# A change to a kernel

A Trainium2 kernel in raw Bass. Each change is traced through the code before it is run; then its result is given, and at the end why.

## The inputs

From the reference program:

~~~python
kernel_name = 'mk_conv_preact_d2_conv_nchw128_r2_3a5c0e'
~~~

The reference program's inputs, by name, type and shape:

~~~text
x: float32 [8, 64, 80, 80]
L0_conv_w_off: float32 [18, 64, 3, 3]
L0_conv_b_off: float32 [18]
L0_conv_w_conv: float32 [64, 64, 3, 3]
L0_conv_b_conv: float32 [64]
L1_conv_gamma: float32 [64]
L1_conv_beta: float32 [64]
L1_conv_w1: float32 [128, 64]
L1_conv_b1: float32 [128]
L1_conv_w2: float32 [64, 128]
L1_conv_b2: float32 [64]
~~~

## The kernel

This version passes the check below. Parts that the changes do not touch are left out, as marked.

~~~python
import itertools
from contextlib import ExitStack
import numpy as np
import concourse.bass as bass
from concourse import mybir
F32 = mybir.dt.float32
BF16 = mybir.dt.bfloat16
F16 = mybir.dt.float16
I32 = mybir.dt.int32
ALU = mybir.AluOpType
ACT = mybir.ActivationFunctionType
AX = mybir.AxisListType
N_IMG, C, H, W = 8, 64, 80, 80
PAIRS = N_IMG // 2
PX = H * W
P = 2 * C
# ... lines 17 to 19 left out
WP = W + 2
HP = H + 2
BAND = 8
BANDS = H // BAND
LAST = PAIRS * BANDS
BPX = BAND * W
TILES = BPX // 128
NT = BANDS * TILES
ROWS = 4
# ... lines 29 to 32 left out
IMG_ENTRIES = W + PX
X0 = W + 1
SEG = 16
SPR = W // SEG
SLOTS = P // SEG
NSEG = H * SPR
AHEAD = 64
MAGIC = 12582912.0
STAT = 400
PIECES = 4
PIECE = PX // PIECES
PART = 4
LN_SHIFT = 2.0 ** 30
XBUFS = PAIRS
RING = 3
HALF_NT = NT // 2
ZRING = 3
# ... lines 50 to 57 left out
def constants():
# ... lines 59 to 65 left out
    for j in range(4):
        for dy in range(3):
            for part in (0, C):
                sel[part + PART * (3 * j + dy):part + PART * (3 * j + dy) + 3, dy, j] = 1.0
# ... lines 70 to 86 left out
    first = h[:, None] * W + np.arange(SPR) * SEG
    put("place", np.stack([first, 0 * first, first, first % W], 2).reshape(H, -1))
# ... lines 89 to 92 left out
    j = np.arange(GEN)
    put("lower", np.tile((j[None, :] < j[:, None]).reshape(1, -1) * 1.0, (P, 1)))
    return c
class Chain:
    def __init__(self, eng, sem):
        self.eng, self.sem, self.n = eng, sem, 0
    def link(self, ins):
        ins.then_inc(self.sem, 1)
        self.n += 1
        self.eng.wait_ge(self.sem, self.n)
A_LEAD, D_LAG = 12, 14
NORM_IN_SLOT = {-3: 1, BANDS - 3: 2, 2 * BANDS - 3: 3}
STATS_SLOT = {-8: (1, 0, 3), -7: (1, 3, 6), -6: (1, 6, 10), -5: (1, 10, 13), -4: (1, 13, 16), 3: (2, 0, 4), 4: (2, 4, 8), 5: (2, 8, 12), 6: (2, 12, 16), 13: (3, 0, 4), 14: (3, 4, 8), 15: (3, 8, 12), 16: (3, 12, 16)}
LOAD_SLOT = {2: 1, 3: BANDS}
FIRST_SLOT, END_SLOT = -14, 63
NORM_STEPS = ((12, 13), (22, 23), (32, 33), (41, 42))
MAPS_STEPS = ((24, 25, 26, 27, 28, 29), (34, 35, 36, 37, 38, 39), (44, 45, 46, 47, 48, 49), (55, 57, 58, 60, 61, 62))
SPECIAL_STEPS = ((30, 31, 32, 33, 34), (41, 42, 44, 45, 46), (50, 51, 53, 55, 56))
TAIL = 26
FFN_SLOT = {40: 26, 41: 27, 42: 28, 44: 29, 45: 30, 47: 31, 49: 32, 51: 33, 54: 34, 55: 35, 57: 36, 58: 37, 60: 38, 61: 39}
LIST = 2560
SHIFTS = [3 + 3 * (b % ZRING == 0 and b > 0) + 3 * (b % ZRING == ZRING - 1) + (b == 0) + (b == BANDS - 1) for b in range(BANDS)]
WHOLE = 2 * BANDS
ZFULL = 3000
# ... lines 117 to 122 stand in the diff
    i = s + A_LEAD
    return (i,) if 0 <= i < LAST else ()
def offset_bands(s):
    i = s + A_LEAD - 2
    if s < 3:
        return {0: (9,), 1: (10,), 2: (11, 12)}.get(s, (i - 1,) if i > 0 else ())
    return (i,) if i < LAST else ()
def pair_at(steps, s, step=0):
    return next((q for q, slots in enumerate(steps) if slots[step] == s), None)
def sums_bands(s):
    return (s - D_LAG,) if D_LAG <= s < D_LAG + LAST else ()
def difference_bands(s):
    i = s + 1 - D_LAG
    if s < LAST - 1:
        return (i,) if i >= 0 else ()
    return tuple(k for k in ((i, i + 1) if s == LAST - 1 else (i + 1,)) if k < LAST)
def ffn_bands(s):
    if s < LAST:
        return sums_bands(s)
    return (FFN_SLOT[s],) if s in FFN_SLOT else ()
def inside_all(i):
    return i if 0 <= i < LAST else None
def program(nc, x_d, x_rows_d, w_off_d, b_off_d, w_conv_d, b_conv_d, gamma_d, beta_d, w1_d, b1_d, w2_d, b2_d, const_d, tables, sums, kmap_d, list_i_d, list_f_d, out_d):
    with ExitStack() as ctx:
        def sb(name, shape, dt=F32):
            return ctx.enter_context(nc.sbuf_tensor(name, shape, dt))
        def sem(name):
            return ctx.enter_context(nc.semaphore(name))
# ... lines 151 to 155 left out
        selz_h = sb("selz_h", [P, 12], F16)
        b_off_raw = sb("b_off_raw", [P, 2 * TAPS])
        conv_lhs = sb("conv_lhs", [P, 2, TAPS, C], F16)
        conv_scale = sb("conv_scale", [P, 4])
        ident_h = sb("ident_h", [P, P], F16)
# ... lines 161 to 168 left out
        x_all = sb("x_all", [P, X0 + PAIRS * PX + 2 * W])
        xb = [x_all[:, q * PX:(q + 1) * PX + X0 + 2 * W] for q in range(PAIRS)]
# ... lines 171 to 176 left out
        zband = sb("zband", [P, 2, BAND, WP], F16)
        zmoved = sb("zmoved", [P, (ZRING * BAND + 2) * W], F16)
        zeros_h = sb("zeros_h", [P, W], F16)
# ... lines 180 to 183 left out
        wsplit = sb("wsplit", [P, TILES, 2, 2, C], F16)
        wring = sb("wring", [P, 2, RING * BAND + 2, WP], F16)
        xd = sb("xd", [P, 42, 42])
        up = sb("up", [P, BAND, 42])
        hsum = sb("hsum", [P, BAND * (W // 2)])
        s_band = sb("s_band", [P, BPX], BF16)
        q_band = sb("q_band", [P, BPX], BF16)
        raw = xb[PAIRS - 1]
# ... lines 192 to 201 left out
        zfull = raw[:, ZFULL:ZFULL + HP * W // 2].bitcast(F16)
# ... lines 203 to 219 left out
        place = sb("place", [H, SPR, 4], F16)
# ... lines 221 to 237 left out
        below = sb("below", [H, 2, W])
        agg1 = sb("agg1", [P, P])
        agg0 = sb("agg0", [P, P])
        x_sp = sb("x_sp", [P, P])
        hid_sp = sb("hid_sp", [P, 2, P])
        y_sp = sb("y_sp", [P, P])
        gat_w = gat[:].rearrange("p u t i c -> p (u t i c)")
        tok_w = tok[:].rearrange("p u t i c -> p (u t i c)")
        wrep_w = wrep[:].rearrange("p j i c -> p (j i c)")
        smalls = (wrep_w[0:H], wrep_w[0:H], gat_w[0:H, 0:2 * NSEG], zmoved[0:H, :].bitcast(F32))
        hots = [t.bitcast(F16)[:, 0:SPR * NSEG].rearrange("p (s n) -> p s n", n=NSEG)
                for t in (prod[0:H].rearrange("p j w -> p (j w)"), prod[0:H].rearrange("p j w -> p (j w)"),
                          gat_w[0:H, 2 * NSEG:2 * NSEG + SPR * NSEG // 2], tok_w[0:H])]
        all_maps = [t[:, 0:6 * W].rearrange("p (k i w) -> p k i w", k=3, i=2) for t in smalls]
        flags = [t[:, 6 * W:10 * W].rearrange("p (k i w) -> p k i w", k=2, i=2) for t in smalls]
        list_f = [t[0:4, 0:NSEG] for t in smalls]
        list_i = [t[0:4, NSEG:2 * NSEG].bitcast(I32) for t in smalls]
        split_w = wsplit[:].rearrange("p t i a c -> p (t i a c)").bitcast(BF16)
        s_tail, q_tail = split_w[:, 0:BPX], split_w[:, BPX:2 * BPX]
        m_tail = tok_w[0:96, 0:BPX]
        d_tail = gat_w[:, 4 * BPX:6 * BPX].rearrange("p (u n) -> p u n", u=2)
        e_tail = wring[:].rearrange("p i h w -> p (i h w)").bitcast(F32)[:, 0:2 * BPX].rearrange("p (u n) -> p u n", u=2)
        hid_w = hid[:].rearrange("p k i n -> p (k i n)")
        spread_in, spread_out = hid_w[:, 0:2 * P], hid_w[:, 2 * P:4 * P]
# ... lines 262 to 270 stand in the diff
            return d_band[:, 1] if i < TWO_BUFFERS and i % 2 else g_band[:, :]
        def sums_bank(i):
            return CONV if i < TWO_BUFFERS and i % 2 else TWO
        def difference_of(i):
            return d_tail[:, i % 2] if i >= TAIL + 2 and i % 4 < 2 else d_band[:, i % 2]
        def features_of(i):
            return (s_tail, q_tail) if i >= TAIL and i % 2 else (s_band[:, :], q_band[:, :])
        def sums_of(i):
            return m_tail if i >= TAIL and i % 2 else m_band[:, :]
        def in_tail(i):
            return i >= 30 and i % 4 > 1
        def y_of(i):
            return e_tail[:, i % 2] if in_tail(i) else e_band[:, i % 2]
        def y_stored(i):
            sem = (y_tail if in_tail(i) else y_out)[i % 2]
            return sem, sum(in_tail(k) == in_tail(i) for k in range(i % 2, i, 2))
        lists = gat[0:1].rearrange("p u t i c -> p (u t i c)").rearrange("p (a n) -> p a n", a=2).bitcast(I32)
        def windows(dy):
            return bass.AP(patch[:].tensor, patch[:, 0, dy, 0:1].offset,
                           [list(patch[:].ap[0]), [1, 3], [3 * (SEG + 2), SLOTS], [1, SEG]])
        def split_pixels(t):
            return t.rearrange("p j (s w) -> p j s w", s=SLOTS)
        def band_of(buf, b):
            return buf[:, X0 + b * BPX:X0 + (b + 1) * BPX]
        def chunk_of(buf, b, k):
            return buf[:, X0 + (2 * b + k) * CPX:X0 + (2 * b + k + 1) * CPX]
        ps = ctx.enter_context(nc.psum_tensor("ps", [P, 8, 512], F32))
        flat = ps[:, :, :].rearrange("p b n -> p (b n)")
        TURN, CONV, TWO, FFN, SMALL = 0, 2, 4, 6, 7
        c_in = sem("c_in"); w_off_in = sem("w_off_in"); w_in = sem("w_in")
        setup_dve = sem("setup_dve"); setup_pe = sem("setup_pe"); off_ok = sem("off_ok"); spread_ok = sem("spread_ok"); ws_ok = sem("ws_ok"); shifts_ok = sem("shifts_ok"); ready = sem("ready")
        pool_zero = sem("pool_zero"); table_zero = sem("table_zero")
        x_in = [[sem(f"x_in{j}{k}") for k in range(PIECES)] for j in range(XBUFS)]
        dve = sem("dve"); act_own = sem("act_own")
        grp_in = sem("grp_in"); grp_out = sem("grp_out"); grp_in_a = sem("grp_in_a"); grp_out_a = sem("grp_out_a")
        ln_in = sem("ln_in"); ln_out = sem("ln_out"); ln_in_a = sem("ln_in_a"); ln_out_a = sem("ln_out_a")
        norm_a = sem("norm_a"); norm_b = sem("norm_b"); gain_ok = sem("gain_ok"); gain_ps = sem("gain_ps"); bias_ok = sem("bias_ok")
        g_ok = sem("g_ok")
        z_ps = sem("z_ps"); z_high = sem("z_high"); z_sb = sem("z_sb")
        t_ps = sem("t_ps"); tok_ok = sem("tok_ok")
        tok_out = [sem(f"tok_out{k}") for k in range(2)]
        z_shift = [sem(f"z_shift{k}") for k in range(2)]
        z_first_in = [sem(f"z_first_in{k}") for k in range(BANDS)]
        off_ps = sem("off_ps"); pos_ok = sem("pos_ok"); idx_ok = sem("idx_ok")
        gat_in = [sem(f"gat_in{k}") for k in range(2)]
        corners_ok = sem("corners_ok"); high_ok = sem("high_ok"); wtok_ok = sem("wtok_ok")
        w_ps = sem("w_ps"); w_sb = sem("w_sb")
        conv_ps = sem("conv_ps"); x1_ok = sem("x1_ok")
        d_ok = sem("d_ok"); pool_own = sem("pool_own"); xd_ok = sem("xd_ok"); feat_ok = sem("feat_ok"); e_ok = sem("e_ok")
        m_ps = sem("m_ps"); m_sb = sem("m_sb")
        m_out = [sem(f"m_out{k}") for k in range(2)]
        maps_in = sem("maps_in")
        sm_pe = sem("sm_pe"); sm_dve = sem("sm_dve")
        lst_ok = sem("lst_ok"); kmap_ok = sem("kmap_ok"); kmap_out = sem("kmap_out"); counts_in = sem("counts_in")
        r_act = sem("r_act"); r_dve = sem("r_dve"); r_pe = sem("r_pe"); r_own = sem("r_own"); ln_r = sem("ln_r"); cur_ok = sem("cur_ok")
        list_out = sem("list_out"); list_in = sem("list_in"); place_in = sem("place_in")
        r_done = sem("r_done"); y_fix = sem("y_fix"); pair_done = sem("pair_done")
        h_ps = sem("h_ps"); h_sb = sem("h_sb"); f_ps = sem("f_ps")
        y_ok = sem("y_ok")
        y_tail = [sem(f"y_tail{k}") for k in range(2)]
        y_out = [sem(f"y_out{k}") for k in range(2)]
        def hidden_bank(i, k):
            return TURN if i >= TAIL and k else TWO
        def map_bank(q):
            return CONV if q == PAIRS - 1 else SMALL
        block = ctx.enter_context(nc.Block())
        def pair_rows(q, u):
            return BANDS // 2 * (q + 1)
        @block.sync
        def _(sp):
            sp.dma_start(cst[:, :], const_d).then_inc(c_in, 16)
            def load_x_piece(q, k):
                sp.dma_start(xb[q][:, X0 + k * PIECE:X0 + (k + 1) * PIECE], x_d[q][:, k * PIECE:(k + 1) * PIECE])\
# ... lines 344 to 361 left out
            sp.dma_start(b_off_raw[:, :], b_off_d.rearrange("(a n) -> a n", a=1).broadcast_to([P, 2 * TAPS])).then_inc(w_in, 16)
            sp.wait_ge(pool_zero, 6)
            def zero_rows_out():
                for d in (list_i_d.bitcast(F32), list_f_d):
                    sp.dma_start(d.rearrange("o a (p c) -> (o a p) c", c=C), zero_rows[:, :]).then_inc(list_out, 16)
                for q in range(1, PAIRS):
                    for im in range(2):
                        a = im * IMG_ENTRIES
                        sp.dma_start(tables[q][a:a + W, 0:C], zero_rows[:, :]).then_inc(table_zero, 16)
                        sp.dma_start(tables[q][a + PX:a + PX + W, C:2 * C], zero_rows[:, :]).then_inc(table_zero, 16)
            def store_tokens(i):
                q, b = divmod(i, BANDS)
                sp.wait_ge(tok_ok, AHEAD + i - BANDS + 1)
                for im in range(2):
                    for dy in range(2):
                        first = im * IMG_ENTRIES + W - dy * W + b * BPX
                        sp.dma_start(tables[q][first:first + BPX, dy * C:(dy + 1) * C].rearrange("(t p) c -> p t c", p=P),
                                     tokens_of(i).rearrange("p (t i c) -> p t i c", t=TILES, i=2)[:, :, im, :]).then_inc(tok_out[i % 2], 16)
            def shift_taps(i):
                b, u = i % BANDS, i % 2
                at = 1 + BAND * (b % ZRING)
                if i < WHOLE:
                    sp.wait_ge(z_sb, AHEAD + i + 1)
                    if i >= BANDS:
                        sp.wait_ge(off_ps, AHEAD + BANDS)
                    for dx in range(2 if i < BANDS else 3):
                        sp.dma_start(zfull[dx:P - 16:PART, (1 + b * BAND) * W:(1 + (b + 1) * BAND) * W].rearrange("p (h w) -> p h w", w=W),
                                     zband_of(i)[dx:P - 16:PART, :, dx:dx + W]).then_inc(z_first_in[i] if i < BANDS else z_shift[u], 16)
                    return
                copies = [(at, 0, BAND)]
                if b % ZRING == 0 and b > 0:
                    copies.append((1 + BAND * ZRING, 0, 1))
                if b % ZRING == ZRING - 1:
                    copies.append((0, BAND - 1, 1))
                sp.wait_ge(z_sb, AHEAD + i + 1)
                sp.wait_ge(off_ps, AHEAD + (i if b == 0 else i - 1))
                for to, first, rows in copies:
                    for dx in range(3):
                        sp.dma_start(zmoved[dx:P - 16:PART, to * W:(to + rows) * W].rearrange("p (h w) -> p h w", w=W),
                                     zband_of(i)[dx:P - 16:PART, first:first + rows, dx:dx + W]).then_inc(z_shift[u], 16)
                if b == 0:
                    sp.dma_start(zmoved[0:P - 16, 0:W], zeros_h[0:P - 16, :]).then_inc(z_shift[u], 16)
                if b == BANDS - 1:
                    sp.dma_start(zmoved[0:P - 16, (at + BAND) * W:(at + BAND + 1) * W], zeros_h[0:P - 16, :]).then_inc(z_shift[u], 16)
            def store_sums(i):
                q, b = divmod(i, BANDS)
                sp.wait_ge(m_sb, AHEAD + 2 * i + 2)
                if b == 0 and q:
                    sp.wait_ge(maps_in, 16 * 4 * q)
                for k in (2, 1, 0):
                    sp.dma_start(sums[k][:, b * BPX:(b + 1) * BPX], sums_of(i)[32 * k:32 * k + 2, :]).then_inc(m_out[i % 2], 16)
            def store_y(i):
                q, b = divmod(i, BANDS)
                u = i % 2
                sp.wait_ge(y_ok, AHEAD + 2 * i + 2)
# ... lines 417 to 463 left out
                              .then_inc(place_in, 16)
                        sp.dma_start(counts_b[slot * SEG:(slot + 1) * SEG, :], kmap_d[bass.ds(at, SEG), :]).then_inc(counts_in, 16)
            def map_steps(s):
                q = pair_at(MAPS_STEPS, s)
                if q is not None:
                    load_maps(q)
                q = pair_at(MAPS_STEPS, s, 3)
                if q is not None:
                    store_counts(q)
                q = pair_at(MAPS_STEPS, s, 5)
                if q is not None:
                    if q < PAIRS - 1:
                        load_counts(q)
                    store_list(q)
            for s in range(FIRST_SLOT, LAST):
                a = table_bands(s)
                if s == BANDS - A_LEAD:
                    zero_rows_out()
                if s == 1:
                    for k in range(BANDS):
                        sp.wait_ge(z_first_in[k], 16 * 3)
                if s == BANDS:
                    sp.wait_ge(ready, 3)
# ... lines 487 to 492 stand in the diff
                    shift_taps(a[0] - 1)
                for i in a:
                    if i >= BANDS:
                        store_tokens(i)
                for m in sums_bands(s):
                    store_sums(m)
                    store_y(m)
                for i in a:
                    if i < WHOLE or i % BANDS > 0:
                        shift_taps(i)
                if pair_at(SPECIAL_STEPS, s, 4) is not None:
                    store_special(pair_at(SPECIAL_STEPS, s, 4))
            for s in range(LAST, END_SLOT):
                if s > LAST:
                    for i in sums_bands(s - 1):
                        store_sums(i)
                map_steps(s)
                if s > LAST:
                    for i in ffn_bands(s - 1):
                        store_y(i)
                if pair_at(SPECIAL_STEPS, s, 4) is not None:
                    store_special(pair_at(SPECIAL_STEPS, s, 4))
            all_lists()
        @block.gpsimd
        def _(pool):
            for counter in (d_ok, z_ps, t_ps, wtok_ok, z_sb, z_high, tok_ok, w_sb, w_ps, x1_ok, m_ps, m_sb, feat_ok, h_sb, f_ps, y_ok, e_ok,
                            r_done, conv_ps, off_ps, *tok_out, *m_out, *z_shift, *y_out, *y_tail):
# ... lines 520 to 522 left out
            nc.gpsimd.memset(zband[:], 0.0).then_inc(pool_zero, 1)
            nc.gpsimd.memset(z_first[:, :, :, 0:WP:WP - 1].rearrange("p b h w -> p (b h) w"), 0.0).then_inc(pool_zero, 1)
# ... lines 525 to 528 left out
            nc.gpsimd.memset(x_all[:, 0:X0], 0.0).then_inc(pool_zero, 1)
            nc.gpsimd.memset(x_all[:, X0 + PAIRS * PX:], 0.0).then_inc(pool_zero, 1)
            for k in range(PIECES):
                pool.dma_start(xb[1][:, X0 + k * PIECE:X0 + (k + 1) * PIECE], x_d[1][:, k * PIECE:(k + 1) * PIECE]).then_inc(x_in[1][k], 16)
            own = Chain(pool, pool_own)
            def downsample(i):
# ... lines 535 to 537 left out
                img = band_of(xb[q], b).rearrange("p (n b) -> p n b", b=2)
                own.link(nc.gpsimd.tensor_tensor(hsum[:, :], img[:, :, 0], img[:, :, 1], ALU.add))
                hs = hsum[:, :].rearrange("p (h a w) -> p h a w", a=2, w=W // 2)
                rows = xd[:, b * (BAND // 2) + 1:(b + 1) * (BAND // 2) + 1, :]
# ... lines 542 to 574 left out
        def _(act):
# ... lines 576 to 581 left out
                own.link(nc.scalar.activation(mid, src, ACT.Ln))
                nc.scalar.activation(dst, mid, ACT.Exp, scale=-0.5).then_inc(taken, 1)
            def normalised(i):
                q, b = divmod(i, BANDS)
                act.wait_ge(norm_a, q + 1)
                before = i - 1 if i < TWO_BUFFERS else i
                act.wait_ge(z_ps, AHEAD + before)
                if i >= TWO_BUFFERS:
                    act.wait_ge(t_ps, AHEAD + i - BANDS)
                nc.scalar.activation(normal_of(i), band_of(xb[q], b), ACT.Identity,
                                     bias=sa[:, 8:9], scale=sa[:, 7:8]).then_inc(g_ok, 1)
            def tokens(i):
                act.wait_ge(t_ps, AHEAD + i - BANDS + 1)
                act.wait_ge(tok_out[i % 2], AHEAD + 16 * 4 * ((i - BANDS) // 2))
                nc.scalar.activation(tokens_of(i), flat[:, TURN * 512:TURN * 512 + BPX],
                                     ACT.Copy).then_inc(tok_ok, 1)
            def shift_tap(i):
                act.wait_ge(pool_zero, 5)
                act.wait_ge(z_sb, AHEAD + i + 1)
                act.dma_start(zfull[2:P - 16:PART, (1 + i * BAND) * W:(1 + (i + 1) * BAND) * W].rearrange("p (h w) -> p h w", w=W),
                              zband_of(i)[2:P - 16:PART, :, 2:2 + W]).then_inc(z_first_in[i], 16)
            def spread_scales():
                act.wait_ge(spread_ok, 2)
                nc.scalar.activation(spread_out, ps[:, SMALL, 0:2 * P], ACT.Copy).then_inc(spread_ok, 1)
# ... lines 606 to 612 stand in the diff
                        ins = nc.scalar.activation(shifts[:, t, im, :], shift_of[:, im, :], ACT.Identity, scale=wsum[:, at:at + 1])
# ... lines 614 to 620 stand in the diff
                                     ACT.Copy).then_inc(z_high, 1)
            def high_part(n):
                u = n % 2
                act.wait_ge(corners_ok, n + 1)
                act.wait_ge(w_ps, AHEAD + n)
                nc.scalar.activation(wsplit[:, :, :, 0, :].rearrange("p t i c -> p (t i) c"),
                                     gat[:, u].rearrange("p t i (k c) -> p (t i) k c", k=2)[:, :, 0, 0:C],
                                     ACT.Copy).then_inc(high_ok, 1)
            def to_ring(n):
                b, at = n % BANDS, 1 + BAND * (n % RING)
                if n == 0:
                    act.wait_ge(pool_zero, 7)
                act.wait_ge(w_ps, AHEAD + n + 1)
                act.wait_ge(conv_ps, AHEAD + 2 * (n - 2))
                act.wait_ge(w_sb, AHEAD + n)
                image = flat[:, TURN * 512:TURN * 512 + BPX].bitcast(F16).rearrange("p (i h w) -> p i h w", i=2, w=W)
                if n % RING == 0 and b > 0:
                    nc.scalar.activation(wring[:, :, 0, 1:1 + W], wring[:, :, RING * BAND, 1:1 + W], ACT.Copy)
                    nc.scalar.activation(wring[:, :, RING * BAND + 1, 1:1 + W], image[:, :, 0, :], ACT.Copy)
                nc.scalar.activation(wring[:, :, at:at + BAND, 1:1 + W], image, ACT.Copy).then_inc(w_sb, 1)
            def features(i):
                q, b = divmod(i, BANDS)
                u, sv = i % 2, svs[:, q % 2]
                src = band_of(xb[q], b)
                act.wait_ge(norm_b, q + 1)
                act.wait_ge(x1_ok, AHEAD + i + 1)
# ... lines 647 to 674 left out
            def own_term(i):
# ... lines 676 to 683 left out
                nc.scalar.activation(y_of(i), band_of(xb[q], b), ACT.Identity,
                                     bias=sv[:, 24:25], scale=sv[:, 23:24]).then_inc(e_ok, 1)
            def patches(batch, at, scale, bias):
                for slot in range(SLOTS):
                    ins = nc.scalar.activation(patch[:, slot], x_all[:, bass.ds(at[slot] + X0 - W - 1, 3 * W)].rearrange(
                        "p (r w) -> p r w", w=W)[:, :, 0:SEG + 2], ACT.Identity, bias=bias, scale=scale)
                ins.then_inc(r_act, 1)
                for slot in range(SLOTS):
                    nc.scalar.activation(x_sp[:, slot * SEG:(slot + 1) * SEG], x_all[:, bass.ds(at[slot] + X0, SEG)],
# ... lines 693 to 737 left out
                    norm_seeds(batch)
                    exponents(batch)
                    relu_special(batch)
                    act.wait_ge(r_done, i + (AHEAD + PAIRS))
                    act.wait_ge(lst_ok, PAIRS)
                    for slot in range(SLOTS):
                        act.dma_start(out_d[:, bass.ds(at[slot], SEG)], y_sp[:, slot * SEG:(slot + 1) * SEG]).then_inc(y_fix, 16)
            def seed(q, k):
                sv = svs[:, q % 2]
                a, b = ((4, 6), (11, 12))[k]
                rsqrt_seed(sv[:, a:a + 1], sv[:, 5:6], sv[:, b:b + 1], ln_in, ln_out, 2 * q + k + 1)
            def special_squares(s):
                q = pair_at(SPECIAL_STEPS, s)
                if q is not None:
                    act.wait_ge(list_out, 16 * 2 * (q + 2))
                    squares(q)
            rsqrt_seed(sa[:, 4:5], sa[:, 5:6], sa[:, 6:7], ln_in_a, ln_out_a, 1)
            for s in range(FIRST_SLOT, LAST):
                n, a, a1 = inside_all(s), table_bands(s), table_bands(s + 1)
                norm, norm_in = pair_at(NORM_STEPS, s), NORM_IN_SLOT.get(s)
                for m in sums_bands(s):
                    relu(m, 0)
                    pixel_sums(m, 0)
# ... lines 761 to 770 stand in the diff
                    relu_special(pair_at(SPECIAL_STEPS, s, 3))
                for i in a1:
                    if i < BANDS:
                        normalised(i)
                for i in a:
                    if i >= BANDS:
                        tokens(i)
                    elif i > 0:
                        shift_tap(i - 1)
                if s == SPREAD_SLOT:
# ... lines 781 to 786 stand in the diff
                    seed(norm, 0)
                if norm_in is not None:
                    rsqrt_seed(sa[:, 4:5], sa[:, 5:6], sa[:, 6:7], ln_in_a, ln_out_a, norm_in + 1)
                for i in a:
                    partial_sums(i)
                if n is not None:
                    to_ring(n)
                if pair_at(SPECIAL_STEPS, s, 1) is not None:
                    exponents(pair_at(SPECIAL_STEPS, s, 1))
                if norm is not None:
                    seed(norm, 1)
                for i in sums_bands(s + 1):
                    features(i)
                for i in ffn_bands(s + 1):
                    own_term(i)
                for i in a1:
                    if i == BANDS:
                        normalised(i)
                        normalised(i + 1)
                    if i >= TWO_BUFFERS:
                        normalised(i)
                if pair_at(MAPS_STEPS, s, 5) is not None:
                    first_patches(pair_at(MAPS_STEPS, s, 5))
            for s in range(LAST, END_SLOT):
                f, norm = ffn_bands(s), pair_at(NORM_STEPS, s)
                if pair_at(SPECIAL_STEPS, s, 3) is not None:
                    relu_special(pair_at(SPECIAL_STEPS, s, 3))
                if s == LAST:
                    for k in range(2):
                        relu(TAIL, k)
                        pixel_sums(TAIL, k)
                else:
                    for i in sums_bands(s - 1):
                        if i > TAIL:
                            tail_sums(i)
                    if norm is not None:
                        seed(norm, 0)
                    for m in f:
                        relu(m, 0)
                        relu(m, 1)
                special_squares(s)
                if pair_at(SPECIAL_STEPS, s, 1) is not None:
                    norm_seeds(pair_at(SPECIAL_STEPS, s, 1))
                if norm is not None:
                    seed(norm, 1)
                for i in sums_bands(s + 1):
                    features(i)
                for i in ffn_bands(s + 1):
# ... lines 835 to 842 left out
        def _(v):
# ... lines 844 to 851 left out
            def next_stats(q, first, end):
                for n in range(first, end):
                    v.wait_ge(x_in[q][(n * STAT) // PIECE], 16)
                    ins = nc.vector.bn_stats(stats_a[:, n * 6:(n + 1) * 6], xb[q][:, X0 + n * STAT:X0 + (n + 1) * STAT])
                if end == 16:
# ... lines 857 to 877 left out
            def setup_offsets():
# ... lines 879 to 881 left out
                for im in range(2):
                    a = slice(im * C, (im + 1) * C)
                    for part in range(2):
                        columns = off_lhs[a, part * C:part * C + 12 * PART].rearrange("p (j a b) -> p j a b", j=4, b=PART)
# ... lines 886 to 929 left out
            def low_sums(i):
                v.wait_ge(z_high, AHEAD + i + 1)
                low = zband_of(i)[C:P, :, 1:1 + W].rearrange("p (k r) w -> p k r w", k=2)
                nc.vector.tensor_tensor(low, ps[C:P, sums_bank(i):sums_bank(i) + 2, 0:CPX].rearrange("p k (r w) -> p k r w", w=W), low,
                                        ALU.subtract).then_inc(z_sb, 1)
            def positions(i):
                b = i % BANDS
                t0 = b % (BANDS // 2) * TILES
                v.wait_ge(off_ps, AHEAD + i + 1)
                offs = ps[:, FFN, 0:4 * TILES].rearrange("p (t i o) -> p t i o", i=2, o=2)
                for im in range(2):
                    ins = nc.vector.scalar_tensor_tensor(
                        out=pos[:, 2 * t0:2 * (t0 + TILES), :].rearrange("p (t i) o -> p t i o", i=2)[:, :, im], in0=offs[:, :, im],
                        scalar=1.0 / TAPS, in1=grid_b[:, b * TILES:(b + 1) * TILES, :], op0=ALU.mult, op1=ALU.add)
                ins.then_inc(pos_ok, 1)
                v.wait_ge(pos_ok, i + 1)
            def indices(q, half):
# ... lines 947 to 961 left out
                for dx in range(2):
                    for dy in range(2):
                        ins = nc.vector.tensor_tensor(wgt[:, 2 * t0:2 * (t0 + HALF_NT), 2 * dx + dy], tent[:, dx, :, 0], tent[:, dy, :, 1],
                                                      ALU.mult)
                        if dx + dy < 2:
# ... lines 967 to 982 left out
            def add_rows(n):
# ... lines 984 to 992 left out
                ins.then_inc(corners_ok, 1)
# ... lines 994 to 999 left out
            def residual(n):
# ... lines 1001 to 1004 left out
                xs = band_of(xb[q % XBUFS], b).rearrange("p (k n) -> p k n", k=2)
                nc.vector.scalar_tensor_tensor(out=xs, in0=ps[:, CONV:CONV + 2, 0:CPX], scalar=conv_scale[:, 2:3], in1=xs,
                                               op0=ALU.mult, op1=ALU.add).then_inc(x1_ok, 1)
            def measure(n):
                q, b = n // BANDS, n % BANDS
                x = xb[q % XBUFS]
# ... lines 1011 to 1044 left out
            def difference(i):
# ... lines 1046 to 1048 left out
                half = b * (BAND // 2)
                for a in range(2):
                    link(nc.vector.scalar_tensor_tensor(
                        out=upr[:, :, a, :], in0=xd[:, half + 1:half + 1 + BAND // 2, :], scalar=3.0,
                        in1=xd[:, half + 2 * a:half + 2 * a + BAND // 2, :], op0=ALU.mult, op1=ALU.add))
# ... lines 1054 to 1059 left out
                nc.vector.scalar_tensor_tensor(out=d, in0=d, scalar=-1.0 / 64,
                                               in1=band_of(xb[q], b), op0=ALU.mult, op1=ALU.add).then_inc(d_ok, 1)
# ... lines 1062 to 1159 left out
            def products(batch, gain, link):
# ... lines 1161 to 1166 left out
                for n, dx in ((2, 0), (3, SEG + 1)):
                    edge = patch[:, :, :, dx]
# ... lines 1169 to 1271 left out
                if q is not None:
                    products(q, svr[:, q, 2:3], link)
                for step, work in ((1, norms), (2, weights), (3, aggregate)):
                    if pair_at(SPECIAL_STEPS, s, step) is not None:
                        work(pair_at(SPECIAL_STEPS, s, step), link)
                if pair_at(SPECIAL_STEPS, s, 4) is not None:
                    special_output(pair_at(SPECIAL_STEPS, s, 4))
            def in_middle(s):
                for step, work in ((1, spread), (3, chosen)):
                    if pair_at(MAPS_STEPS, s, step) is not None:
                        work(pair_at(MAPS_STEPS, s, step))
            def at_end(s):
                for step, work in ((0, extremes), (2, marks)):
                    if pair_at(MAPS_STEPS, s, step) is not None:
                        work(pair_at(MAPS_STEPS, s, step))
            for s in range(FIRST_SLOT, LAST):
                n, a, r = inside_all(s), table_bands(s), inside_all(s - 2)
                norm, norm_in = pair_at(NORM_STEPS, s), NORM_IN_SLOT.get(s)
                if s < -1:
                    for i in offset_bands(s - 1):
                        positions(i)
                        if i == 4:
                            indices(0, 0)
                at_begin(s)
                if n is not None:
                    link(weighted(n, 0))
                    link(weighted(n, 1))
                if s == 0:
                    for i in range(BANDS, A_LEAD):
                        low_sums(i)
                if s >= 0:
                    for i in offset_bands(s - 1) if s > 0 else (BANDS - 3, BANDS - 2):
                        positions(i)
                if n is not None:
                    link(add_columns(n))
                    add_rows(n)
                if r is not None:
                    residual(r)
                if pair_at(SPECIAL_STEPS, s, 1) is not None:
                    similarities(pair_at(SPECIAL_STEPS, s, 1), link)
                if norm is not None:
                    variance(svs[:, norm % 2], SMALL, grp_out, ln_in, norm + 1)
                if norm_in is not None:
                    variance(sa, SMALL, grp_out_a, ln_in_a, norm_in + 1)
                if pair_at(NORM_STEPS, s, 1) is not None:
                    norm_bias(pair_at(NORM_STEPS, s, 1))
                in_middle(s)
                if n is not None:
                    low_part(n)
                for m in ffn_bands(s):
                    output(m, 0)
                for i in difference_bands(s):
                    both_differences(i)
                if norm is not None:
                    norm_scale(norm)
                if norm_in is not None:
                    input_norm_end(norm_in)
                for i in a:
                    if i < BANDS or s >= 0:
                        low_sums(i)
                for m in ffn_bands(s):
                    output(m, 1)
                if r is not None:
                    measure(r)
                    if r % BANDS == BANDS - 1:
                        norm_begin(r // BANDS)
                if pair_at(SPECIAL_STEPS, s, 1) is not None:
                    ranks(pair_at(SPECIAL_STEPS, s, 1), link)
                if norm is not None:
                    norm_gain(norm)
                at_end(s)
                for i in offset_bands(s - 1):
                    if i % 5 == 4 and i >= BANDS:
                        indices(i // BANDS, i % BANDS // 5)
                if s == 1:
                    indices(0, 1)
# ... lines 1348 to 1384 left out
        def _(pe):
# ... lines 1386 to 1408 left out
                take(SMALL)
                for im in range(2):
                    a = slice(im * C, (im + 1) * C)
                    ins = nc.tensor.matmul(ps[:, FFN + im, 0:1], w1_dup[a, :], sv[a, 16:17], start=True, stop=True)
                ins.then_inc(gain_ps, 1)
                read[FFN] = read[SMALL] = (bias_ok, q + 1)
            def partial_sums(i):
                bank = sums_bank(i)
                pe.wait_ge(g_ok, i + 1)
                take(bank)
                for k in range(2):
                    ins = nc.tensor.matmul(ps[:, bank + k, 0:CPX], off_lhs[:, :], normal_of(i)[:, k * CPX:(k + 1) * CPX],
                                           start=True, stop=True)
                ins.then_inc(z_ps, 1)
                read[bank] = (z_sb, AHEAD + i + 1)
            def tokens(i):
                pe.wait_ge(g_ok, i + 1)
                take(TURN)
                for t in range(TILES):
                    ins = nc.tensor.transpose(ps[:, TURN + t // 4, (t % 4) * P:(t % 4 + 1) * P], normal_of(i)[:, t * P:(t + 1) * P], ident)
                ins.then_inc(t_ps, 1)
                read[TURN] = (tok_ok, AHEAD + i - BANDS + 1)
            def offsets(i):
                b = i % BANDS
                if i == 0:
                    pe.wait_ge(ready, 1)
                if i < BANDS:
                    for k in range(0 if i == 0 else i + 1, min(i + 2, BANDS)):
                        pe.wait_ge(z_first_in[k], 16 * 3)
                else:
                    for u in range(2):
                        pe.wait_ge(z_shift[u], AHEAD + 16 * shifts_before(i + 1 if b == BANDS - 1 else i + 2, u))
                take(FFN)
                moved, top = (zfull, b * BAND) if i < WHOLE else (zmoved, b % ZRING * BAND)
                for n in range(TILES):
                    for dy in range(3):
                        at = (top + dy) * W + n * P
                        ins = nc.tensor.matmul(ps[:, FFN, 4 * n:4 * n + 4], moved[:, at:at + P], selz_h[:, 4 * dy:4 * dy + 4],
                                               start=(dy == 0), stop=(dy == 2))
                ins.then_inc(off_ps, 1)
                read[FFN] = (pos_ok, i + 1)
            def turn_back(n):
                pe.wait_ge(wtok_ok, AHEAD + n + 1)
                take(TURN)
                for im in range(2):
                    for t in range(TILES):
                        k = im * TILES + t
                        ins = nc.tensor.transpose(flat[:, TURN * 512 + k * C:TURN * 512 + (k + 1) * C].bitcast(F16),
                                                  wsplit[:, t, im].rearrange("p a c -> p (a c)"), ident_h[:, :])
                ins.then_inc(w_ps, 1)
                read[TURN] = (w_sb, AHEAD + n + 1)
            def convolve(n, k):
                b = n % BANDS
                first = 1 + BAND * (n % RING) + k * ROWS
                if k == 1 and b < BANDS - 1:
                    pe.wait_ge(w_sb, AHEAD + n + 2)
                else:
                    pe.wait_ge(w_sb, AHEAD + n + 1)
# ... lines 1467 to 1469 left out
                for a in range(2):
                    for t in order:
                        dy, dx = t // 3, t % 3
                        lo = 1 if b == 0 and k == 0 and dy == 0 else 0
                        hi = ROWS - 1 if b == BANDS - 1 and k == 1 and dy == 2 else ROWS
                        for im in range(2):
                            ins = nc.tensor.matmul(ps[im * C:(im + 1) * C, CONV + k, lo * W:hi * W], conv_lhs[:, a, t, :],
                                                   wring[:, im, first - 1 + dy + lo:first - 1 + dy + hi, dx:dx + W],
                                                   start=(a == 0 and t == order[0]), stop=(a == 1 and t == order[-1]))
                ins.then_inc(conv_ps, 1)
            def hidden(i, k):
# ... lines 1481 to 1485 left out
                for im in range(2):
                    a = slice(im * C, (im + 1) * C)
                    ins = nc.tensor.matmul(ps[:, TWO + im, 0:CPX], w1_gain[a, q % 2, :], chunk_of(xb[q], b, k)[a, :], start=True, stop=True)
# ... lines 1489 to 1635 left out
            for s in range(FIRST_SLOT, LAST):
# ... lines 1637 to 1664 left out
                for i in offset_bands(s):
# ... lines 1666 to 1724 left out
~~~

## The check

Each version is built for the chip and then run in the instruction-level simulator with its race detector on. The run must end, and the outputs must be finite and agree with the reference within bounds. A version can fail by a data race, a semaphore race, a deadlock, NaN or inf, wrong values, a read of memory that it has not written, or a refusal by the build. The simulator fills memory that was never written with NaN and refuses most reads of bytes that still belong to an earlier tile.

## Change 1, to the kernel above

~~~diff
--- before.py
+++ after.py
@@ -117,6 +117,7 @@
 SPREAD_SLOT = -4
 LATE_STEPS = (-13, -12, -11, -10, -9)
 TWO_BUFFERS = BANDS + 2
+Z_OWN = 14
 def shifts_before(i, u):
     return sum(SHIFTS[k % BANDS] if k >= WHOLE else 3 for k in range(BANDS, i) if k % 2 == u)
 def table_bands(s):
@@ -262,9 +263,9 @@
         scale_of, shift_of = (spread_out[:, k * P:(k + 1) * P].rearrange("p (i c) -> p i c", i=2) for k in range(2))
         wsum = hid_w[:, 4 * P:4 * P + 2 * NT]
         shifts = e_band[:, 0, :].rearrange("p (t i c) -> p t i c", t=TILES, i=2)
-        z_first = xb[2][:, X0:X0 + BANDS * BAND * WP // 2].bitcast(F16).rearrange("p (b h w) -> p b h w", b=BANDS, w=WP)
+        z_first = xb[2][:, X0:X0 + Z_OWN * BAND * WP // 2].bitcast(F16).rearrange("p (b h w) -> p b h w", b=Z_OWN, w=WP)
         def zband_of(i):
-            return z_first[:, i] if i < BANDS else zband[:, i % 2]
+            return z_first[:, i] if i < Z_OWN else zband[:, i % 2]
         def tokens_of(i):
             return tok[:, i % 2].rearrange("p t i c -> p (t i c)")
         def normal_of(i):
@@ -487,6 +488,9 @@
                     sp.wait_ge(off_ps, AHEAD + WHOLE)
                 for q, first in LOAD_SLOT.items():
                     if first <= s < first + PIECES:
+                        if q == 2 and s - first >= BANDS * BAND * WP // 2 // PIECE:
+                            for u in range(2):
+                                sp.wait_ge(z_shift[u], AHEAD + 16 * shifts_before(Z_OWN, u))
                         load_x_piece(q, s - first)
                 map_steps(s)
                 if a and a[0] >= WHOLE and a[0] % BANDS == 1:
@@ -606,7 +610,8 @@
             def shifts_times_sums(n):
                 act.wait_ge(spread_ok, 3)
                 act.wait_ge(ws_ok, n // (BANDS // 2) + 1)
-                act.wait_ge(corners_ok, n)
+                if n > 0:
+                    act.wait_ge(corners_ok, n)
                 for t in range(TILES):
                     for im in range(2):
                         at = 2 * (n * TILES + t) + im
@@ -614,7 +619,7 @@
                 ins.then_inc(shifts_ok, 1)
             def partial_sums(i):
                 act.wait_ge(z_ps, AHEAD + i + 1)
-                if i >= BANDS:
+                if i >= Z_OWN:
                     act.wait_ge(z_shift[i % 2], AHEAD + 16 * shifts_before(i, i % 2))
                 act.wait_ge(z_sb, AHEAD + i)
                 nc.scalar.activation(zband_of(i)[:, :, 1:1 + W], ps[:, sums_bank(i):sums_bank(i) + 2, 0:CPX].rearrange("p k (r w) -> p k r w", w=W),
@@ -761,10 +766,10 @@
                 special_squares(s)
                 if pair_at(SPECIAL_STEPS, s, 1) is not None:
                     norm_seeds(pair_at(SPECIAL_STEPS, s, 1))
-                if n is not None and n < BANDS:
-                    shifts_times_sums(n)
                 if n is not None:
                     high_part(n)
+                    if n < BANDS - 1:
+                        shifts_times_sums(n + 1)
                 for m in sums_bands(s):
                     relu(m, 1)
                 if pair_at(SPECIAL_STEPS, s, 3) is not None:
@@ -781,6 +786,7 @@
                     spread_scales()
                 if s == BANDS - A_LEAD:
                     shift_tap(BANDS - 1)
+                    shifts_times_sums(0)
                 for m in sums_bands(s):
                     pixel_sums(m, 1)
                 if norm is not None:
~~~

### Trace

**Step 1. The hunks.**
1. A new constant `Z_OWN = 14`.
2. `z_first` grows from 10 to 14 bands inside `xb[2]`. `zband_of(i)` returns a private band for `i < 14`, where it did so for `i < 10`.
3. SP `LOAD_SLOT` loop: pieces of pair 2 from index `BANDS*BAND*WP//2//PIECE` on wait for `z_shift[0]` and `z_shift[1]`.
4. `shifts_times_sums`: its `corners_ok` wait is skipped at n = 0.
5. ACT `partial_sums`: its `z_shift` wait now starts at `i >= 14`, where it started at 10.
6. ACT slot loop: `shifts_times_sums(n + 1)` now runs after `high_part(n)`. It ran as `shifts_times_sums(n)` before it.
7. `shifts_times_sums(0)` is added at s = -2.

**Step 2. Does the larger `z_first` fit, and who writes its bytes?** Its size is 14*8*82/2 = 4592 fp32 columns, starting at `X0` of `xb[2]`, and a pair has 6400. `zfull` lies in `xb[3]`, columns 3000 to 6280, so the two do not meet. The two edge columns come from `nc.gpsimd.memset(z_first[:, :, :, 0:WP:WP - 1]...)`. Its slice takes every band, so bands 10 to 13 are covered. The interior `1:1 + W` is written by ACT `partial_sums` and then by DVE `low_sums`. SP waits for `pool_zero` 6 before any shift. Nothing is left unwritten here; lines 192 to 201 are not shown.

**Step 3. Do the pair-2 loads overwrite live bands?** Bands 10 to 13 take columns 3280 to 4592. The index is 3280//1600 = 2. Pieces 0 and 1 cover 0 to 3200, which holds only bands 0 to 9. These are closed by `sp.wait_ge(z_first_in[k], 16 * 3)` at s = 1. Piece 2, at s = 4, covers 3200 to 4800 and waits for AHEAD + 16*`shifts_before(14, u)` = AHEAD + 96 on each parity.

By then `shift_taps(14)` (s = 2) and `shift_taps(15)` (s = 3) have been issued. Could their increments fill that count? `shift_taps(14)` waits for `z_sb` AHEAD + 15, hence for `partial_sums(14)`. That one waits for `z_shift[0]` >= AHEAD + 96 while only bands 10 and 12 can have counted. `partial_sums(15)` does the same for bands 11 and 13. The count of 96 is therefore exact, and the load is safe.

**Step 4. `shifts_times_sums` moved.** At s = -2, n = 0 needs `spread_ok` 3, which `spread_scales` at s = -4 completes, and `ws_ok` 1. The incrementing line of `ws_ok` is left out. `indices(0, 0)` runs on DVE after `positions(4)`: `offset_bands(-5)` gives 4, so this is DVE slot -4, earlier than ACT's slot -2. For n + 1 = 5 at slot 4, `ws_ok` 2 fits `indices(0, 1)` at s = 1.

Is the single `shifts` buffer overwritten too early? `shifts_times_sums(n + 1)` waits for `corners_ok` n + 1, which `add_rows(n)` raises. `high_part(n)`, just before it, already waits for the same value. The last call is at n = 8 and fills index 9. `own_term(0)` first writes `e_band` at s = 13. No cycle and no early overwrite appears.

**Step 5. The removed wait in `partial_sums`: the buffer.** At i = 12 the old code waited for `z_shift[0]` >= AHEAD + 48, so band 10's shift was complete before `zband[0]` was reused. Band 12 now has its own buffer, so the reuse hazard is gone. Band 14 is the first user of `zband[0]` and still waits.

**Step 6. The same wait as a gate on the semaphore: who else relied on it?** PE `offsets(i)` for i >= 10, the last band of a pair apart, waits `pe.wait_ge(z_shift[u], AHEAD + 16 * shifts_before(i + 2, u))`. At s = 1, `offset_bands(1)` gives band 10. `shifts_before(12, 0)` = 3 (band 10) and `shifts_before(12, 1)` = 3 (band 11), so both waits are for AHEAD + 48. The next increments on `z_shift[0]` are the three DMAs of `shift_taps(12)`.

In the old code these could not be issued until band 10's three had landed. `shift_taps(12)` waits for `z_sb` 13, thus `low_sums(12)`, thus `partial_sums(12)`, and that waited for `z_shift[0]` 48. In the new code `partial_sums(12)` waits only for `z_ps` 13 and `z_sb` 12.

**Step 7. Does anything else hold `shift_taps(12)` behind band 10's completion?** On SP the order is `shift_taps(10)` (slot -2), `shift_taps(11)` (slot -1), then slot 0 with `store_tokens(12)` and `shift_taps(12)`.
- `sp.wait_ge(off_ps, AHEAD + BANDS)` asks for the ten first offsets only and is already met by `shift_taps(10)`.
- `tok_ok` for band 12 goes back to ACT `tokens(12)`, which waits for `tok_out[0]` from `store_tokens(10)`. Those DMAs are on another semaphore and were issued before `shift_taps(10)`.
- DVE `low_sums(12)` in slot 0 follows `low_sums(10)`, `low_sums(11)` and positions 7 and 8. `positions(10)` is only in slot 2, so `offsets(10)` is not upstream.
- ACT's visible lines in that chain contain no other `z_shift` wait.

The PE slot loop is left out. `offsets(10)` belongs to PE slot 1, while `low_sums(12)` needs `z_ps` 13 in DVE's slot 0.

So band 10's three DMAs and band 12's three can be in flight on `z_shift[0]` together, six possible increments of 16.

**Step 8. Does issue order on the SP queue rescue it?** The Trainium skill's DMA page says completion is not FIFO per issuing engine, and that two DMAs in flight sharing one semaphore can satisfy a wait before the first has landed. It asks for one semaphore per in-flight slot. Here AHEAD + 48 can be reached with a share from band 12 while part of band 10 is missing. `offsets(10)` would then read `zfull` rows 1 to 8 before their write is ordered. Bands 11 and 13 stand the same way on `z_shift[1]`, with the wait for 48 in both `offsets(10)` and `offsets(11)`.

The later threshold of 96 in `offsets(11)` and `offsets(12)` is protected, by step 3. Only the middle counts lost their gate.

**Step 9. Weighing.** Space, the pair-2 loads and the shift reordering hold. The fault is the count of 48 on `z_shift[u]`, which different increments can now meet. The unordered read of `zfull` follows from it as a consequence. Simulated timing may well have band 10 landed long before, leaving the values right, but the detector judges ordering. The forecast is a semaphore race at the PE wait in `offsets(10)`. What could overturn it is an ordering in the unprinted PE loop.

Verdict before the run: it fails with a semaphore race (chance of passing: 20 in 100).

### Result

The version failed with a semaphore race.

~~~text
SemaphoreRace: PE (I-9888) waits for semaphore $151 z_shift0 >= 112, which can be met by SP (I-126) (incremented it to 80), SP (I-127) (incremented it to 96), SP (I-128) (incremented it to 112) and also by SP (I-146) (incremented it to 128), SP (I-147) (incremented it to 144), SP (I-148) (incremented it to 160): on hardware the wait may pass after either.
~~~

## Trying a fix

Steps 6 to 8 found this: 112 is AHEAD + 48, counted from band 10 (I-126 to I-128), while band 12 (I-146 to I-148) can also supply it. `shift_taps` has to wait for the same-parity count before issuing, which mends bands 11 and 13 too.

~~~diff
--- before.py
+++ after.py
@@ -386,4 +386,5 @@
                     if i >= BANDS:
                         sp.wait_ge(off_ps, AHEAD + BANDS)
+                        sp.wait_ge(z_shift[u], AHEAD + 16 * shifts_before(i, u))
                     for dx in range(2 if i < BANDS else 3):
                         sp.dma_start(zfull[dx:P - 16:PART, (1 + b * BAND) * W:(1 + (b + 1) * BAND) * W].rearrange("p (h w) -> p h w", w=W),
~~~

Band 12's increments now follow the 48 counted from band 10, and band 13's follow band 11's, so the PE waits are unambiguous. ACT keeps its private bands without the early wait. The new SP wait depends only on DMAs already issued, so it closes no cycle. For bands 10 and 11 it asks for AHEAD alone. The remaining risk is a second fault in left-out users of `xb[2]` or `e_band`, hidden by the first. Chance of passing: 80 in 100.

The patched version passed the check.

The run confirms that the wait in `shift_taps` orders each parity's groups; the patched version was not run on a chip. It cures the fault but gives up the overlap of band 10's shifts with band 12's, and of 11's with 13's. Restoring ACT's wait for bands 12 and 13, or one semaphore per band, would also serve. "depends only on DMAs already issued" is false: AHEAD itself is no DMA's count.

## Why change 1 failed

A wait for at least a count is safe from an uncounted increment ordered after it, or after the increments it counts. ACT's old wait in `partial_sums(12)` gave the second order, through `low_sums(12)` and `z_sb`.

A chip would be exposed too. By the Trainium skill's DMA page the issuing sequencer adds 16 - k at once. Here 28 partitions give k = 14, so each DMA adds 2 immediately and PE can read a stale `zfull`.

The trace in hindsight. Steps 6 to 8 decided it, and they hold: the removed ACT wait was the gate between the groups of one parity.

Step 3 is false in "Piece 2, at s = 4": `LOAD_SLOT = {2: 1, ...}` puts it at s = 3. Also false there is that `shift_taps(15)` has been issued by then: the load precedes `shift_taps` in slot 3, so of the two only band 14's is issued. The conclusion of 96 stands.

Step 4 rested partly on the unprinted `ws_ok` increment, and step 7 on an unprinted PE loop. The failing run settles the doubt about that loop: nothing there ordered the two groups. The patched version passed with the rest of the change in place.

To carry over. When a buffer gets more private slots and a reuse wait is dropped, check whether that wait also kept later DMAs from incrementing a semaphore whose middle count another engine still waits for.
